# Two cross-attention layers with top-1 and top-2 mixture-of-experts feed-forward blocks

A Trainium2 kernel in Tile, and a series of changes to it. Each change is traced through the code, then its result is given.

The kernel handles 4096 tokens of width 256 as 32 tiles of 128 rows, through two layers of cross-attention and routed experts. Its emitters put small functions on a timeline with `at` and `core`; `emit` sorts them by time and calls them, and the framework derives semaphores and slot waits from the order of those calls. The Tensor engine multiplies fp16 high and low halves into PSUM, the Scalar and Vector engines evacuate and split, and the Pool engine does softmax arithmetic, `rstd` and indirect DMAs. In layer 1, `route` runs as a generator that `spread` advances one step per event, once for each round of `RG` = 8 tiles. Gates and normalization statistics go to `XN2` in DRAM, from which the experts gather rows before they scatter-add into the output.

## The inputs

The reference program's inputs, by name, type and shape:

~~~text
x: float32 [4, 1024, 256]
ctx_768: float32 [4, 64, 192]
mask_BxS2_bk0: bool [4, 64]
L0_xattn_W_q: float32 [256, 512]
L0_xattn_W_k: float32 [192, 512]
L0_xattn_W_v: float32 [192, 512]
L0_xattn_W_o: float32 [512, 256]
L0_xattn_b_o: float32 [256]
L0_ffn_Wr: float32 [256, 8]
L0_ffn_W1: float32 [8, 256, 1024]
L0_ffn_W2: float32 [8, 1024, 256]
L1_xattn_w_q: float32 [256, 1024]
L1_xattn_w_k: float32 [192, 1024]
L1_xattn_w_v: float32 [192, 1024]
L1_xattn_w_o: float32 [1024, 256]
L1_xattn_b_o: float32 [256]
L1_ffn_Wg: float32 [256, 8]
L1_ffn_W11: float32 [8, 256, 512]
L1_ffn_W12: float32 [8, 256, 512]
L1_ffn_W2: float32 [8, 512, 256]
~~~

## The kernel

This version passes the check below. Parts that the changes do not touch are left out, as marked.

~~~python
from contextlib import nullcontext
import concourse.bass as bass
import concourse.tile as tile
from concourse import mybir
from concourse.bass import ds
from concourse.masks import make_identity
F32 = mybir.dt.float32
F16 = mybir.dt.float16
BF16 = mybir.dt.bfloat16
I32 = mybir.dt.int32
U8 = mybir.dt.uint8
AF = mybir.ActivationFunctionType
ALU = mybir.AluOpType
AX = mybir.AxisListType
PSUM = bass.MemoryType.PSUM
DRAM = bass.MemoryType.DRAM
T = 4096
D = 256
NT = T // 128
E = 8
CAP = 640
HA = 384
MAXT = (2 * T + E * 127) // 128
G = 4
DX = D + 2
DV = D + E
XS = 640 // 128 + 1
RG = 8
WAVES = (2 * RG - E + 1, 2 * RG, 2 * RG, MAXT - 6 * RG + E - 1)
EPS = 1e-5
S_X = 2.0 ** 11
S_R = 2.0 ** 8
S_M = 2.0 ** 10
S_P = 2.0 ** 12
S_V = 2.0 ** 8
S_L = S_P * S_V
S_WR = S_L / S_R
S_A = 2.0 ** 10
# ... lines 39 to 43 left out
NEG = -(2.0 ** 100)
TM = {}
def tm(name, default):
    return TM.get(name, default)
class Net:
    def __init__(self, tc, a, out):
        self.tc, self.nc, self.a, self.out = tc, tc.nc, a, out
    def at(self, t, fn, *args):
        self.ev.append((t, len(self.ev), fn, args))
    def core(self, t, fn, *args):
        def go():
            with self.tc.issue_after(self.tail) if self.tail else nullcontext():
                self.tail = fn(*args).ins
        go.__name__ = fn.__name__
        self.at(t, go)
    def emit(self):
        ev, self.ev = self.ev, []
        for _, _, fn, args in sorted(ev, key=lambda x: x[:2]):
            fn(*args)
    def split(self, hi, lo, src, scale):
        nc = self.nc
        nc.scalar.activation(hi, src, AF.Copy, scale=scale)
        nc.vector.scalar_tensor_tensor(lo, src, scale, hi, ALU.mult, ALU.subtract)
    def mm3(self, out, pairs, first=True, last=True):
        nc = self.nc
        n = len(pairs)
        for i, (ah, al, bh, bl) in enumerate(pairs):
            nc.tensor.matmul(out, ah, bh, start=first and i == 0, stop=False)
            nc.tensor.matmul(out, ah, bl, start=False, stop=False)
            r = nc.tensor.matmul(out, al, bh, start=False, stop=last and i == n - 1)
        return r
    def pmm(self):
        return self.ps.tile([128, 512], F32, name="mm", tag="mm", bufs=3)
    def ptr(self):
        return self.ps.tile([128, 512], F32, name="tr", tag="tr", bufs=3)
    def pacc(self):
        return self.ps.tile([128, DV], F32, name="acc", tag="acc", bufs=2)
    def pair_rows(self, t, i):
        return t[i * 128:(i + 2) * 128, :].rearrange("(k p) d -> p k d", p=128)
    def consts(self, cp):
        nc = self.nc
        t = lambda shape, dt, name: cp.tile(shape, dt, name=name)
# ... lines 86 to 128 left out
    def ctx_setup(self, cp, st):
        nc = self.nc
        cx = st.tile([128, 2, 192], F32, name="cx")
        nc.sync.dma_start(cx, self.a["ctx_768"].rearrange("b k c -> (b k) c").rearrange("(r p) c -> p r c", p=128))
        self.cTh = cp.tile([96, 2, 256], F16, name="cTh")
        self.cTl = cp.tile([96, 2, 256], F16, name="cTl")
# ... lines 135 to 141 left out
    def router_setup(self, cp, st, w, name):
        nc = self.nc
        f = st.tile([128, 2, E], F32, name="wr" + name)
# ... lines 145 to 148 left out
        wr = cp.tile([128, 2, E], F32, name="wrc" + name)
        nc.vector.tensor_tensor(wr, f, ps[:, None, 0:E].to_broadcast([128, 2, E]), ALU.subtract)
        h = cp.tile([128, 2, E], F16, name="wrh" + name)
        l = cp.tile([128, 2, E], F16, name="wrl" + name)
        self.split(h, l, wr, S_WR)
        return wr, h, l
    def block_diagonal(self, st):
        self.bd = {}
        for n in ("kh", "kl", "vh", "vl"):
            t = self.bd[n] = st.tile([128, 4, 4, 2, 64], F16, name="bd" + n)
            self.nc.vector.memset(t[0:64, :, :, 1, :], 0.0)
            self.nc.vector.memset(t[64:128, :, :, 0, :], 0.0)
    def attn_setup(self, st, t0, dt, Mh, Ml, Vh, Vl, wq, wk, wv, wo, bo, wr, H, first=False):
        nc = self.nc
        kv, bd, s = {}, self.bd, {}
        def load():
            for n, w, shape in (("k", wk, [96, 2, 512]), ("q", wq, [128, 2, 512]), ("v", wv, [96, 2, 512]),
                                ("o", wo, [128, 4, 256])):
                f = s["f" + n] = st.tile(shape, F32, name="w" + n, tag="wf", bufs=4)
                nc.sync.dma_start(f, w.rearrange("(c p) n -> p c n", p=shape[0]))
            s["b"] = st.tile([1, DV], F32, name="bo", tag="bo")
            nc.sync.dma_start(s["b"][:, 0:D], bo[None, :])
            s["bc"] = st.tile([128, 2], F32, name="boc", tag="boc")
            nc.sync.dma_start(s["bc"], bo.rearrange("(c p) -> p c", p=128))
        def convert(n):
            for x in "hl":
                s[n + x] = st.tile([96, 2, 512], F16, name="w" + n + x, tag="w" + n + x)
            for c in range(2):
                self.split(s[n + "h"][:, c, :], s[n + "l"][:, c, :], s["f" + n][:, c, :], S_A)
        def convert_o():
            for x in "hl":
                s["o" + x] = st.tile([128, 4, DV], F16, name="wo" + x, tag="wo" + x)
                s["b" + x] = st.tile([1, DV], F16, name="bo" + x, tag="bo" + x)
            for j in (0, 2):
                self.split(s["oh"][:, j:j + 2, 0:D], s["ol"][:, j:j + 2, 0:D], s["fo"][:, j:j + 2, :], S_A)
        def woT(jj):
            if jj == 0:
                s["oT"] = st.tile([128, 4, 2, 128], F32, name="woT", tag="woT")
# ... lines 187 to 203 left out
        def wqT(jj):
            if jj == 0:
                for x in "hl":
                    s["q" + x] = st.tile([128, 4, 256], F16, name="wq" + x, tag="wq" + x)
            if True:
# ... lines 209 to 214 left out
                mq = st.tile([128, 2], F32, name="mq", tag="mq", bufs=2)
                nc.vector.tensor_reduce(mq, v, AX.X, ALU.add)
                qc = st.tile([128, 2, 256], F32, name="qc", tag="qc")
# ... lines 218 to 237 left out
        def m(j, c, b0):
            ps = self.pmm()
            cs = slice(c * 128, (c + 1) * 128)
            js = slice(j * 128, (j + 1) * 128)
            self.mm3(ps[:, b0 * 128:], [(s["qh"][:, j, cs], s["ql"][:, j, cs], f(bd["kh"][:, j, b0:]), f(bd["kl"][:, j, b0:]))])
            self.split(Mh[:, b0:, c, js], Ml[:, b0:, c, js], ps[:, b0 * 128:].rearrange("p (b n) -> p b n", n=128), sm)
        def m0(c):
            ps = self.pmm()
            cs = slice(c * 128, (c + 1) * 128)
            for j in range(4):
                self.mm3(ps[:, j * 128:(j + 1) * 128],
                         [(s["qh"][:, j, cs], s["ql"][:, j, cs], f(bd["kh"][:, j, 0:1]), f(bd["kl"][:, j, 0:1]))])
            self.split(Mh[:, 0, c, :], Ml[:, 0, c, :], ps, sm)
        def vo_mm(o, j, b, cs):
            f = lambda t: t[:, j, b].rearrange("p h k -> p (h k)")
            self.mm3(o, [(f(bd["vh"]), f(bd["vl"]), s["oh"][:, j, cs], s["ol"][:, j, cs])], last=False)
            nc.tensor.matmul(o, self.row64, s["bh"][:, cs], start=False, stop=False)
            nc.tensor.matmul(o, self.row64, s["bl"][:, cs], start=False, stop=True)
        def vr(j):
            ps = self.pacc()
            for b in range(4):
                vo_mm(ps[:, b * E:(b + 1) * E], j, b, slice(D, DV))
            self.split(Vh[:, :, j, D:], Vl[:, :, j, D:], ps[:, 0:4 * E].rearrange("p (b e) -> p b e", b=4), 1.0 / S_A)
        def vo(b, jj):
            ps = self.pmm()
            for j in range(2):
                vo_mm(ps[:, j * 256:(j + 1) * 256], 2 * jj + j, b, slice(0, D))
            js = slice(2 * jj, 2 * jj + 2)
            self.split(Vh[:, b, js, 0:D], Vl[:, b, js, 0:D], ps.rearrange("p (j n) -> p j n", j=2), 1.0 / S_A)
# ... lines 267 to 282 left out
        for j in range(4):
            for c in range(2):
                k = 2 * j + c
                if first:
                    at(0.8 + 0.1 * k, m, j, c, 1)
                    at((0.55 + 0.05 * c if j == 0 else 1.5 + 0.5 * j + 0.1 * c), vo, j, c)
                else:
                    at(0.4 + 0.04 * k, m, j, c, 0)
                    at(0.65 + 0.04 * k, vo, j, c)
            at(0.65 + 0.01 * j if first else 0.64 + 0.08 * j, vr, j)
    def stats(self, t, xs, mv, then=None):
        nc, s = self.nc, {}
        def stat():
            s["st"] = self.sp.tile([128, 2, 6], F32, name="lnst", tag="lnst", bufs=3)
            for k, x in enumerate(xs()):
                nc.vector.bn_stats(s["st"][:, k, :], x)
        def aggr():
            for k, m in enumerate(mv()):
                nc.vector.bn_aggr(m, s["st"][:, k, :])
            if then:
                then()
        self.at(t, stat)
        self.at(t + 0.4, aggr)
    def var_pair(self, t, xs, var):
        nc = self.nc
        def one(k):
            j = self.sp.tile([128, D], BF16, name="junk", tag="junk", bufs=1)
            nm = self.sp.tile([128, 1], F32, name="lnnm", tag="lnnm", bufs=2)
            nc.scalar.activation(j, xs()[k], AF.Copy, scale=-(D ** -1.5), accum_out=nm)
            nc.scalar.activation(j, xs()[k], AF.Square, scale=D ** -0.5, bias=nm, accum_out=var()[:, k:k + 1])
        self.at(t, one, 0)
        self.at(t + 0.5, one, 1)
    def rstd(self, out, var, scale):
        nc = self.nc
        nc.gpsimd.tensor_scalar(out, var, EPS, scale ** -2, ALU.add, ALU.mult)
        nc.gpsimd.tensor_tensor(out, out, self.mhalf[:, 0:out.shape[-1]], ALU.pow)
    def xT_pair(self, t, xn, out):
        nc, s = self.nc, {}
        def tr():
            s["ps"] = self.ptr()
            v = s["ps"].rearrange("p (c t n) -> p c t n", c=2, t=2)
            for k, x in enumerate(xn()):
                for c in range(2):
                    r = nc.tensor.transpose(v[:, c, k, :], x[:, c * 128:(c + 1) * 128], self.ident)
            return r
        f = lambda t: t.rearrange("p c t n -> p (c t n)")
        def hi():
            s["h"] = self.sp.tile([128, 2, 2, 128], F16, name="xTh", tag="xTh", bufs=4)
            nc.scalar.activation(f(s["h"]), s["ps"], AF.Copy, scale=S_R)
        def lo():
            l = self.sp.tile([128, 2, 2, 128], F16, name="xTl", tag="xTl", bufs=4)
            nc.vector.scalar_tensor_tensor(f(l), s["ps"], S_R, f(s["h"]), ALU.mult, ALU.subtract)
            out(s["h"], l)
# ... lines 336 to 338 left out
    def attn_unit(self, a, t, x, rs, m, bias, acc, first, last, wr=None, lg=None, res=None, fused=False):
        nc, s = self.nc, {}
        flat = lambda t: t.rearrange("p h k -> p (h k)")
        def sim():
            s["sim"] = self.pmm()
            (xh, xl), (Mh, Ml, _, _) = x(), m()
            r = self.mm3(s["sim"], [(xh[:, c, :], xl[:, c, :], Mh[:, c, :], Ml[:, c, :]) for c in range(2)],
                         last=bias is None)
            if bias is not None:
                r = nc.tensor.matmul(s["sim"], self.onesb, bias(), start=False, stop=True)
            return r
        def mx():
            s["e"] = self.sp.tile([128, 8, 64], F32, name="e", tag="e", bufs=self.nbuf)
            nc.scalar.copy(flat(s["e"]), s["sim"])
            s["mx"] = self.sp.tile([128, 8], F32, name="mx", tag="mx", bufs=4)
            nc.vector.tensor_reduce(s["mx"], s["sim"].rearrange("p (h k) -> p h k", h=8), AX.X, ALU.max)
        def sub():
            nc.gpsimd.tensor_tensor(s["e"], s["e"], s["mx"][:, :, None].to_broadcast([128, 8, 64]), ALU.subtract)
        def exp():
            nc.scalar.activation(s["e"], s["e"], AF.Exp, scale=rs())
        def add():
            s["sm"] = self.sp.tile([128, 8], F32, name="sme", tag="sme", bufs=4)
            nc.vector.tensor_reduce(s["sm"], s["e"], AX.X, ALU.add)
            nc.vector.reciprocal(s["sm"], s["sm"])
        def mul():
            nc.gpsimd.tensor_tensor(s["e"], s["e"], s["sm"][:, :, None].to_broadcast([128, 8, 64]), ALU.mult)
        def tr():
            ef = flat(s["e"])
            s["pt"] = self.ptr()
            for j in range(4):
                r = nc.tensor.transpose(s["pt"][:, j * 128:(j + 1) * 128], ef[:, j * 128:(j + 1) * 128], self.ident)
            return r
        def hi():
            s["ph"] = self.sp.tile([128, 512], F16, name="ph", tag="ph", bufs=self.nbuf - 1)
            nc.scalar.activation(s["ph"], s["pt"], AF.Copy, scale=S_P)
        def lo():
            s["pl"] = self.sp.tile([128, 512], F16, name="pl", tag="pl", bufs=self.nbuf - 1)
            nc.vector.scalar_tensor_tensor(s["pl"], s["pt"], S_P, s["ph"], ALU.mult, ALU.subtract)
        def out():
            _, _, Vh, Vl = m()
            js = lambda j: slice(j * 128, (j + 1) * 128)
            mm = [(acc(), s["ph"][:, js(j)], s["pl"][:, js(j)], Vh[:, j, :], Vl[:, j, :]) for j in range(4)]
            if last:
                (xh, xl), (wh, wl) = x(), wr()
                mm[1:1] = [(acc()[:, D:], xh[:, c, :], xl[:, c, :], wh[:, c, :], wl[:, c, :]) for c in range(2)]
            for i, (o, ah, al, bh, bl) in enumerate(mm):
                r = self.mm3(o, [(ah, al, bh, bl)], first=first and i == 0, last=last and i == len(mm) - 1)
            return r
        def evac():
            if fused:
                nc.vector.scalar_tensor_tensor(res(), acc()[:, 0:D], 1.0 / S_L, res(), ALU.mult, ALU.add)
            else:
                s["y"] = self.sp.tile([128, D], F32, name="ao", tag="ao", bufs=2)
                nc.scalar.activation(s["y"], acc()[:, 0:D], AF.Copy, scale=1.0 / S_L)
            nc.vector.tensor_copy(lg(), acc()[:, D:])
        def resid():
            nc.gpsimd.tensor_tensor(res(), s["y"], res(), ALU.add)
        for n, dt, fn in (("sim", 0.0, sim), ("mx", 1.5, mx), ("sub", 2.3, sub), ("exp", 3.5, exp), ("add", 4.2, add),
                          ("mul", 5.2, mul), ("tr", 8.9, tr), ("hi", 9.5, hi), ("lo", 10.1, lo), ("out", 13.1, out)):
            (self.core if n in ("sim", "tr", "out") else self.at)(t + tm(a + n, dt), fn)
        if last:
            self.at(t + tm(a + "evac", 14.6), evac)
            if not fused:
                self.at(t + tm(a + "resid", 15.0), resid)
    def spread(self, t, dt, gen):
        gen = gen()
        done = [False]
        def step():
            if not done[0]:
                try:
                    next(gen)
                except StopIteration:
                    done[0] = True
        for k in range(70):
            self.at(t + k * dt, step)
        def finish():
            for _ in gen:
                pass
        self.at(t + 70 * dt, finish)
    def first_max(self, r, L, tag, oh=None):
        nc, rp = self.nc, self.rp
        B = [128, RG, E]
        mx = rp.tile([128, RG], F32, name="lmx" + tag, tag="lmx" + tag)
        nc.vector.tensor_reduce(mx, L, AX.X, ALU.max)
        yield
        eq = rp.tile(B, F32, name="eq", tag="eq")
# ... lines 425 to 434 left out
    def prefix(self, oh, carry):
        nc = self.nc
        cnt = self.pacc()[:, 0:RG * E].rearrange("p (t e) -> p t e", e=E)
        nc.tensor.matmul(cnt, self.triu, oh, start=True, stop=False)
        nc.tensor.matmul(cnt, self.ones, carry[:, None, :].to_broadcast([128, RG, E]), start=False, stop=False)
        for k in range(RG - 1):
            n = RG - 1 - k
            nc.tensor.matmul(cnt[:, k + 1:, :], self.ones, oh[:, k:k + 1, :].to_broadcast([128, n, E]),
                             start=False, stop=k == RG - 2)
        return cnt
    def count(self, oh, carry):
        nc = self.nc
        s = self.rp.tile([128, E], F32, name="cs", tag="cs")
        nc.vector.tensor_reduce(s, oh.rearrange("p t e -> p e t"), AX.X, ALU.add)
        nc.vector.tensor_tensor(carry, carry, s, ALU.add)
    def l0_attention(self, t0, P):
        nc, a = self.nc, self.a
        S = [dict() for _ in range(NT)]
        grp, lg = {}, {}
        xs = lambda i: grp[i // G][:, i % G, 0:D]
        mvx = lambda i: grp[i // G][:, i % G, D:DX]
        def load(g):
            grp[g] = self.sp.tile([128, G, DX], F32, name="xg", tag="xg", bufs=5)
            nc.sync.dma_start(grp[g][:, :, 0:D],
                              a["x"][g * G * 128:(g + 1) * G * 128, :].rearrange("(k p) d -> p k d", p=128))
        def var(i):
            if "v" not in S[i]:
                S[i]["v"] = self.sp.tile([128, 2], F32, name="lnv", tag="lnv", bufs=1)
            return S[i]["v"]
        def rs(i):
            r = self.sp.tile([128, 2], F32, name="lnrs", tag="lnrs", bufs=3)
            self.rstd(r, S[i]["v"], 1.0 / (S_R * S_M))
            for k in range(2):
                S[i + k]["rs"] = r[:, k:k + 1]
        def put(i, h, l):
            for k in range(2):
                S[i + k]["xT"] = (h[:, :, k, :], l[:, :, k, :])
        def acc(i):
            if "acc" not in S[i]:
                S[i]["acc"] = self.pacc()
            return S[i]["acc"]
        def store(i):
            nc.sync.dma_start(self.pair_rows(self.X1, i), grp[i // G][:, i % G:i % G + 2, :])
            nc.gpsimd.tensor_copy(self.mv1[:, i:i + 2, :], grp[i // G][:, i % G:i % G + 2, D:DX])
        def lgr(r):
            if r not in lg:
                lg[r] = self.rp.tile([128, RG, E], F32, name="lg", tag="lg", bufs=2)
            return lg[r]
# ... lines 483 to 502 left out
    def l0_route(self, lg, r):
        nc, rp = self.nc, self.rp
        B = [128, RG, E]
        R = dict(rv=rp.tile([128, RG], F32, name="rv", tag="rv"), oh=rp.tile(B, F16, name="oh", tag="oh"))
# ... lines 507 to 510 left out
        t3 = rp.tile(B, F32, name="t3", tag="t3")
        nc.vector.tensor_tensor(t3, cnt, oh, ALU.mult)
        yield
        pos = rp.tile([128, RG], F32, name="pos", tag="pos")
# ... lines 515 to 518 left out
        ge = rp.tile(B5, F32, name="ge5", tag="ge5")
        nc.vector.tensor_tensor(ge, pos[:, :, None].to_broadcast(B5), self.thr, ALU.is_gt)
        yield
        ch = rp.tile([128, RG], F32, name="ch", tag="ch")
        nc.vector.tensor_reduce(ch, ge, AX.X, ALU.add)
        yield
        lf = rp.tile([128, RG], F32, name="lf", tag="lf")
        nc.vector.scalar_tensor_tensor(lf, ch, -128.0, pos, ALU.mult, ALU.add)
        hf = rp.tile([128, RG], F32, name="hf", tag="hf")
# ... lines 528 to 537 left out
        t = lambda n: rp.tile([128, RG], F32, name=n, tag=n)
# ... lines 539 to 569 left out
    def l0_table(self):
        nc = self.nc
        ps = self.pacc()
        for t in range(NT):
            nc.tensor.matmul(ps[:, 0:E * XS], self.olo[:, t, :], self.ohi[:, t, :], start=t == 0, stop=t == NT - 1)
        nc.vector.tensor_scalar(self.gidx, ps[:, 0:E * XS], 2048.0, None, ALU.add)
    def l0_experts(self, t0, P, wp, hp):
        nc, a = self.nc, self.a
        half = (0, HA), (HA, CAP)
        X = [dict() for _ in range(E)]
        def weights(e):
            s = X[e]
            for x in "hl":
                s["w1" + x] = wp.tile([128, 2, 1024], F16, name="w1" + x, tag="w1" + x)
                s["w2" + x] = wp.tile([128, 8, D], F16, name="w2" + x, tag="w2" + x)
            w1 = a["L0_ffn_W1"][e].rearrange("(c p) n -> p c n", p=128)
            w2 = a["L0_ffn_W2"][e].rearrange("(f p) n -> p f n", p=128)
            for c in range(2):
                f = wp.tile([128, 1024], F32, name="wst", tag="wst", bufs=2)
                nc.sync.dma_start(f, w1[:, c, :])
                self.split(s["w1h"][:, c, :], s["w1l"][:, c, :], f, S_W0)
            for c in range(2):
                f = wp.tile([128, 4, D], F32, name="wst", tag="wst", bufs=2)
                nc.sync.dma_start(f, w2[:, 4 * c:4 * c + 4, :])
                self.split(s["w2h"][:, 4 * c:4 * c + 4, :], s["w2l"][:, 4 * c:4 * c + 4, :], f, S_W0)
        def gather(e):
            X[e]["xr"] = []
            for k in range(5):
                xr = hp.tile([128, DX], F32, name="exr", tag="exr", bufs=5)
# ... lines 599 to 602 left out
        def norm(e):
            for xr in X[e]["xr"]:
                rs = hp.tile([128, 1], F32, name="ers", tag="ers", bufs=5)
                self.rstd(rs, xr[:, D + 1:D + 2], 1.0)
                nc.vector.tensor_scalar(xr[:, 0:D], xr[:, 0:D], xr[:, D:D + 1], rs, ALU.subtract, ALU.mult)
        def xT(e):
            s = X[e]
            s["xh"] = hp.tile([128, 2, CAP], F16, name="exh", tag="exh")
            s["xl"] = hp.tile([128, 2, CAP], F16, name="exl", tag="exl")
# ... lines 612 to 621 left out
        def g1(e, q):
# ... lines 623 to 625 left out
            hh = s["hh", q] = hp.tile([128, 8, HA], F16, name="hh", tag="hh")
            hl = s["hl", q] = hp.tile([128, 8, HA], F16, name="hl", tag="hl")
# ... lines 628 to 634 left out
        def g2(e, q):
            s = X[e]
            lo, hi = half[q]
            for k in range((hi - lo) // 128):
                ks = slice(k * 128, (k + 1) * 128)
                acc = self.pacc()[:, 0:D]
                self.mm3(acc, [(s["hh", q][:, f, ks], s["hl", q][:, f, ks], s["w2h"][:, f, :], s["w2l"][:, f, :])
                               for f in range(8)])
                y = hp.tile([128, DX], F32, name="ey", tag="ey", bufs=2)
                nc.gpsimd.memset(y[:, D:], 0.0)
                nc.scalar.activation(y[:, 0:D], acc, AF.Copy, scale=1.0 / (S_H0 * S_W0))
                r0 = T + (E * HA + e * (CAP - HA) if q else e * HA) + k * 128
                nc.sync.dma_start(self.EO[r0:r0 + 128, :], y)
        order = [(e, q) for e in range(E - 2) for q in range(2)] + [(e, q) for q in range(2) for e in (E - 2, E - 1)]
        t, start = t0, {}
# ... lines 650 to 661 left out
    def l1_attention(self, U, K, vp):
        nc = self.nc
        S = [dict() for _ in range(NT)]
        grp, mv, rg, mg = {}, {}, {}, {}
        NBT = NT // 4
        xs = lambda i: grp[i // 2][:, i % 2, 0:D]
        mvx = lambda i: mvg(i // RG)[:, i % RG, 0:2]
        def mvg(r):
            if r not in mg:
                mg[r] = self.rp.tile([128, RG, 2 + E], F32, name="mg", tag="mg", bufs=2)
            return mg[r]
        def load_mv(b, u):
            t = []
            for n, src, shape in (("m1", self.M1, [128, 2, 512]), ("v1", self.V1, [128, 4, DV])):
                for i in range(2):
                    m = vp.tile(shape, F16, name=n + "hl"[i], tag=n + "hl"[i])
                    nc.sync.dma_start(m.rearrange("p c n -> p (c n)"), src[i, b, u])
                    t.append(m)
            mv[b, u] = t
        def load(g):
            grp[g] = self.sp.tile([128, 2, DX], F32, name="xg", tag="xg", bufs=5)
            nc.sync.dma_start(grp[g], self.pair_rows(self.X1, 2 * g))
        def gather(i):
            y = S[i]["gy"] = self.sp.tile([128, DX], F32, name="gy", tag="gy", bufs=3)
            nc.gpsimd.indirect_dma_start(
                out=y[:, :], out_offset=None, in_=self.EO[0:T + E * HA, :] if (i + 1) * 128 <= HA else self.EO,
                in_offset=bass.IndirectOffsetOnAxis(ap=self.crowi[:, i:i + 1], axis=0))
        def combine(i):
            y = S[i]["gy"][:, 0:D]
            nc.scalar.activation(y, y, AF.Identity, scale=self.cfac[:, i:i + 1], bias=self.cadd[:, i:i + 1])
            nc.vector.tensor_tensor(xs(i), xs(i), y, ALU.add)
        def var(i):
            if "v" not in S[i]:
                S[i]["v"] = self.sp.tile([128, 2], F32, name="lnv", tag="lnv", bufs=1)
            return S[i]["v"]
        def rs(i):
            r = self.sp.tile([128, 2], F32, name="lnrs", tag="lnrs", bufs=3)
            self.rstd(r, S[i]["v"], 1.0 / (S_R * S_M))
            for k in range(2):
                S[i + k]["rs"] = r[:, k:k + 1]
        def put(i, h, l):
            for k in range(2):
                S[i + k]["xT"] = (h[:, :, k, :], l[:, :, k, :])
        def acc(i):
            if "acc" not in S[i]:
                S[i]["acc"] = self.pacc()
            return S[i]["acc"]
        def rgr(r):
            if r not in rg:
                rg[r] = self.rp.tile([128, RG, E], F32, name="lg", tag="lg", bufs=2)
            return rg[r]
        def store(i):
            dst = self.out[i * 128:(i + 2) * 128, :]
            nc.sync.dma_start(self.pair_rows(self.XN2, i)[:, :, 0:D], grp[i // 2][:, :, 0:D])
            nc.sync.dma_start(dst.rearrange("(k p) d -> p k d", p=128), grp[i // 2][:, :, 0:D])
        def route(r):
            yield from self.l1_route(rgr(r), r, mvg(r)[:, :, 1], mvg(r)[:, :, 2:])
            nc.sync.dma_start(
                self.XN2[r * RG * 128:(r + 1) * RG * 128, D:].rearrange("(k p) d -> p k d", p=128), mvg(r))
        self.routed = []
        for i in range(NT):
# ... lines 723 to 729 left out
            if i % 2 == 0:
                self.at(t - 20, load, i // 2)
                self.xT_pair(t + tm("1xT", -4.0), lambda i=i: [xs(i), xs(i + 1)], lambda h, l, i=i: put(i, h, l))
                self.var_pair(t + tm("1var", -4.0), lambda i=i: [xs(i), xs(i + 1)], lambda i=i: var(i))
                self.at(t + tm("1rs", -1.0), rs, i)
            for u in range(2):
                self.attn_unit("1" if 2 * i + u < K else "2", t + u * P, lambda i=i: S[i]["xT"], lambda i=i: S[i]["rs"], lambda b=b, u=u: mv[b, u],
                               None, lambda i=i: acc(i), u == 0, u == 1, lambda: self.Wr1[1:],
                               lambda i=i: rgr(i // RG)[:, i % RG, :], lambda i=i: xs(i),
                               True)
            if i % 2 == 1:
                j = i - 1
                w = t + P + tm("1st", 16.0)
                self.stats(w, lambda j=j: [xs(j), xs(j + 1)], lambda j=j: [mvx(j), mvx(j + 1)], lambda j=j: store(j))
            if i % RG == RG - 1:
                edge = i == NT - 1
                dt = 0.1 if edge else tm("1rdt", 0.3)
                self.spread(w + 1 - 1.8 * edge, dt, lambda r=i // RG: route(r))
                self.routed.append(w + 1.2 - 1.8 * edge + 70 * dt)
    def l1_route(self, lg, r, var, gates):
        nc, rp = self.nc, self.rp
        B, B2 = [128, RG, E], [128, 2, RG, E]
        bc = lambda t: t[:, :, None].to_broadcast(B)
        oh2 = rp.tile(B2, F16, name="oh2", tag="oh2")
        rv2 = rp.tile([128, 2, RG], F32, name="rv2", tag="rv2")
        R = dict(oh=oh2[:, 0], rv=rv2[:, 0, :])
        yield from self.first_max(R, lg, "a")
        mx = R["mx"]
        l2 = rp.tile(B, F32, name="l2", tag="l2")
        nc.vector.scalar_tensor_tensor(l2, oh2[:, 0], NEG, lg, ALU.mult, ALU.add)
        yield
        R = dict(oh=oh2[:, 1], rv=rv2[:, 1, :])
        yield from self.first_max(R, l2, "b")
        oh = rp.tile(B, F16, name="oh12", tag="oh12")
        nc.vector.tensor_tensor(oh, oh2[:, 0], oh2[:, 1], ALU.add)
# ... lines 765 to 767 left out
        t3 = rp.tile(B2, F32, name="t3", tag="t3")
        nc.vector.tensor_tensor(t3, cnt[:, None, :, :].to_broadcast(B2), oh2, ALU.mult)
        yield
        pos = rp.tile([128, 2, RG], F32, name="pos", tag="pos")
# ... lines 772 to 774 left out
        si = rp.tile([128, 2, RG], I32, name="si", tag="si")
        nc.vector.tensor_scalar(si, pos, -1.0, None, ALU.add)
        yield
        hi = rp.tile([128, 2, RG], I32, name="shi", tag="shi")
        nc.vector.tensor_scalar(hi, si, 7, None, ALU.arith_shift_right)
        lo = rp.tile([128, 2, RG], I32, name="slo", tag="slo")
        nc.vector.tensor_scalar(lo, si, 127, None, ALU.bitwise_and)
        yield
        hf = rp.tile([128, 2, RG], F32, name="hf", tag="hf")
        nc.vector.scalar_tensor_tensor(hf, rv2, -float(T // 128), hi, ALU.mult, ALU.add)
        lf = rp.tile([128, 2, RG], F32, name="lf", tag="lf")
# ... lines 786 to 788 left out
        rs = rp.tile([128, RG], F32, name="rs3", tag="rs3")
        self.rstd(rs, var, 1.0)
        g.tensor_tensor(lg, lg, bc(mx), ALU.subtract)
        g.tensor_tensor(lg, lg, bc(rs), ALU.mult)
        yield
        nc.scalar.activation(lg, lg, AF.Exp, scale=1.0 / S_L)
        yield
        sm = rp.tile([128, RG], F32, name="pm", tag="pm")
        nc.vector.tensor_reduce(sm, lg, AX.X, ALU.add)
        yield
        nc.vector.reciprocal(sm, sm)
        yield
        g.tensor_tensor(lg, lg, bc(sm), ALU.mult)
        t4 = rp.tile(B, F32, name="t4", tag="t4")
        g.tensor_tensor(t4, lg, oh, ALU.mult)
        yield
        nc.vector.tensor_reduce(sm, t4, AX.X, ALU.add)
# ... lines 806 to 808 left out
        yield
        g.tensor_tensor(gates, t4, bc(sm), ALU.mult)
        yield
        acc = self.pacc()[:, 0:256]
        n = 0
        for k in range(RG):
            t = r * RG + k
            for i in range(2):
                ol = rp.tile([128, 128], F16, name="ol", tag="ol", bufs=4)
                nc.vector.tensor_scalar(ol, self.iota[:, 0:128], lf[:, i, k:k + 1], self.tokv1[:, t:t + 1],
                                        ALU.is_equal, ALU.mult)
                oi = rp.tile([128, 256], F16, name="oi", tag="oi", bufs=4)
                nc.vector.tensor_scalar(oi, self.iota_m, hf[:, i, k:k + 1], None, ALU.is_equal)
                nc.tensor.matmul(acc, ol, oi, start=n == 0, stop=n == 2 * RG - 1)
                n += 1
                yield
        nc.vector.tensor_tensor(self.tab1, self.tab1, acc, ALU.add)
    def l1_counts(self, rp, add):
        nc = self.nc
        ps = self.pacc()
        nc.tensor.matmul(ps[:, 0:E], self.ones, self.carry1, start=True, stop=True)
        ci = rp.tile([128, E], I32, name="ci", tag="ci")
        nc.vector.tensor_scalar(ci, ps[:, 0:E], float(add), None, ALU.add)
        nc.vector.tensor_scalar(ci, ci, 7, None, ALU.arith_shift_right)
        nt = rp.tile([128, E], F32, name="nt", tag="nt")
        nc.vector.tensor_copy(nt, ci)
        return nt
    def l1_plan(self, rp, n, nt, done, name, plan):
        nc, kp = self.nc, self.kp
        B = [128, n, E]
        end = rp.tile([128, E], F32, name="end", tag="end")
        nc.vector.tensor_tensor_scan(end, self.one8, nt, 0.0, ALU.mult, ALU.add)
        adj = rp.tile([128, E], F32, name="adj", tag="adj")
        nc.vector.tensor_tensor(adj, self.ebase, end, ALU.subtract)
        nc.vector.tensor_tensor(adj, adj, nt, ALU.add)
        if done is not None:
            nc.vector.tensor_tensor(adj, adj, done, ALU.add)
        it = self.iota_t[:, 0:n]
        ge = rp.tile(B, F32, name="ge", tag="ge")
        nc.vector.tensor_tensor(ge, it[:, :, None].to_broadcast(B), end[:, None, :].to_broadcast(B), ALU.is_ge)
        et = rp.tile([128, n], F32, name="et", tag="et")
        nc.vector.tensor_reduce(et, ge, AX.X, ALU.add)
        nc.vector.tensor_scalar(et, et, float(E - 1), None, ALU.min)
        etab = kp.tile([128, n], I32, name="etab" + name)
        nc.vector.tensor_copy(etab, et)
        ohE = kp.tile(B, F32, name="ohE" + name)
# ... lines 855 to 857 left out
        c = rp.tile([128, n], F32, name="c", tag="c")
# ... lines 859 to 863 left out
        t16 = rp.tile([128, 256], F16, name="t16", tag="t16")
        nc.vector.tensor_copy(t16, pt[:, 0:256])
        ps = self.pacc()
        for h in range(2):
            sel = rp.tile([128, n], F16, name="sel", tag="sel", bufs=2)
            nc.vector.tensor_scalar(sel, c, self.iota_p[:, h:h + 1], None, ALU.is_equal)
            nc.tensor.matmul(ps[:, 0:n], t16[:, h * 128:(h + 1) * 128], sel, start=h == 0, stop=h == 1)
        v = rp.tile([128, n], F32, name="v", tag="v")
        nc.vector.tensor_copy(v, ps[:, 0:n])
        occ = rp.tile([128, n], F32, name="occ", tag="occ")
        nc.vector.tensor_scalar(occ, v, 0.0, None, ALU.is_equal)
        g0 = rp.tile([128, n], F32, name="g0", tag="g0")
        nc.vector.tensor_scalar(g0, v, 0.0, None, ALU.is_gt)
        nc.vector.tensor_tensor(v, v, g0, ALU.subtract)
        pad = rp.tile([128, 1], F32, name="pad", tag="pad")
        nc.vector.tensor_scalar(pad, self.iota_p[:, 0:1], float(T - 2048), None, ALU.add)
        nc.vector.scalar_tensor_tensor(v, occ, pad[:, 0:1], v, ALU.mult, ALU.add)
        sidx = kp.tile([128, n], I32, name="sidx" + name)
        nc.vector.tensor_scalar(sidx, v, 2048.0, None, ALU.add)
        plan.update(etab=etab, sidx=sidx, ohE=ohE, end=end)
    def plan(self, w, plan):
# ... lines 885 to 889 left out
        if not last:
            d = self.rp.tile([128, E], F32, name="dn", tag="dn")
# ... lines 892 to 896 left out
            else:
                self.done = self.kp.tile([128, E], F32, name="done")
                nc.vector.tensor_copy(self.done, d)
    def l1_weights(self, st, e):
        nc, a, W = self.nc, self.a, self.W
        for n, w in (("1", a["L1_ffn_W11"]), ("2", a["L1_ffn_W12"])):
            f = st.tile([128, 2, 512], F32, name="lst", tag="wst", bufs=2)
            nc.sync.dma_start(f, w[e].rearrange("(c p) n -> p c n", p=128))
            self.split(W[n + "h"][:, e], W[n + "l"][:, e], f, S_W1)
        f = st.tile([128, 4, 256], F32, name="lst", tag="wst", bufs=2)
        nc.sync.dma_start(f, a["L1_ffn_W2"][e].rearrange("(j p) n -> p j n", p=128))
        self.split(W["oh"][:, e], W["ol"][:, e], f, S_W1)
    def l1_experts(self, times, hp, plan, src, out, deep=0):
        nc, W = self.nc, self.W
        n = len(times)
        S = [dict() for _ in range(n)]
        last = {}
        def reg(t):
            ld = lambda: nc.tensor.value_load(plan["etab"][0:1, t:t + 1], min_val=0, max_val=E - 1)
            if t - 3 in last:
                with self.tc.issue_after(last[t - 3].ins):
                    S[t]["e"] = ld()
            else:
                S[t]["e"] = ld()
        def w(t, k, i):
            return W[k][:, ds(S[t]["e"], 1), i, :].rearrange("p a n -> p (a n)")
        def gather(t):
            s = S[t]
            s["xr"] = hp().tile([128, DX + E], F32, name="gx", tag="gx", bufs=3 + deep)
            nc.gpsimd.indirect_dma_start(
                out=s["xr"][:, :], out_offset=None, in_=src,
                in_offset=bass.IndirectOffsetOnAxis(ap=plan["sidx"][:, t:t + 1], axis=0))
        def rstd(t):
            S[t]["rs"] = hp().tile([128, 1], F32, name="grs", tag="grs", bufs=3)
            self.rstd(S[t]["rs"], S[t]["xr"][:, D + 1:DX], 1.0)
        def norm(t):
            x = S[t]["xr"]
            nc.vector.tensor_scalar(x[:, 0:D], x[:, 0:D], x[:, D:D + 1], S[t]["rs"], ALU.subtract, ALU.mult)
        def xT(t):
            s = S[t]
            s["ps"] = self.ptr()
            for c in range(2):
                r = nc.tensor.transpose(s["ps"][:, c * 128:(c + 1) * 128], s["xr"][:, c * 128:(c + 1) * 128], self.ident)
            return r
        def xhi(t):
            s = S[t]
            s["xh"] = hp().tile([128, 256], F16, name="gxh", tag="gxh", bufs=3 + deep)
            nc.scalar.activation(s["xh"], s["ps"][:, 0:256], AF.Copy, scale=S_X)
        def xlo(t):
            s = S[t]
            s["xl"] = hp().tile([128, 256], F16, name="gxl", tag="gxl", bufs=3 + deep)
            nc.vector.scalar_tensor_tensor(s["xl"], s["ps"][:, 0:256], S_X, s["xh"], ALU.mult, ALU.subtract)
        def gate(t):
            s = S[t]
            s["g"] = hp().tile([128, 1], F32, name="gt", tag="gt", bufs=4)
            g8 = hp().tile([128, E], F32, name="g8", tag="g8", bufs=4)
            nc.vector.tensor_tensor(g8, s["xr"][:, DX:], plan["ohE"][:, t, :], ALU.mult)
            nc.vector.tensor_reduce(s["g"], g8, AX.X, ALU.add)
        js = lambda j: slice(j * 128, (j + 1) * 128)
        sc = 1.0 / (S_X * S_W1)
        def gv(t, k):
            s = S[t]
            s[k] = self.pmm()
            return self.mm3(s[k], [(s["xh"][:, js(c)], s["xl"][:, js(c)], w(t, k + "h", c), w(t, k + "l", c))
                                   for c in range(2)])
        def silu(t):
            s = S[t]
            s["s"] = hp().tile([128, 512], F32, name="gs", tag="gs", bufs=1 + deep)
            nc.scalar.activation(s["s"], s["1"], AF.Silu, scale=sc)
        def mul(t):
            s = S[t]
            s["h"] = hp().tile([128, 512], F32, name="gh", tag="gh", bufs=2 + deep)
            nc.vector.scalar_tensor_tensor(s["h"], s["2"], sc, s["s"], ALU.mult, ALU.mult)
        def hT(t):
            s = S[t]
            s["pt"] = self.ptr()
            for j in range(4):
                r = nc.tensor.transpose(s["pt"][:, js(j)], s["h"][:, js(j)], self.ident)
            return r
        def hhi(t):
            s = S[t]
            s["hh"] = hp().tile([128, 512], F16, name="ghh", tag="ghh", bufs=2 + deep)
            nc.scalar.activation(s["hh"], s["pt"], AF.Copy, scale=S_H1)
        def hlo(t):
            s = S[t]
            s["hl"] = hp().tile([128, 512], F16, name="ghl", tag="ghl", bufs=2 + deep)
            nc.vector.scalar_tensor_tensor(s["hl"], s["pt"], S_H1, s["hh"], ALU.mult, ALU.subtract)
        def g2(t):
            s = S[t]
            s["acc"] = self.pacc()[:, 0:D]
            last[t] = self.mm3(s["acc"], [(s["hh"][:, js(j)], s["hl"][:, js(j)], w(t, "oh", j), w(t, "ol", j))
                                          for j in range(4)])
            return last[t]
        def scatter(t):
            s = S[t]
            y = hp().tile([128, D], F32, name="gyo", tag="gyo", bufs=2 + deep)
            nc.vector.tensor_scalar(y, s["acc"], s["g"][:, 0:1], 1.0 / (S_H1 * S_W1), ALU.mult, ALU.mult)
            nc.gpsimd.indirect_dma_start(
                out=out, out_offset=bass.IndirectOffsetOnAxis(ap=plan["sidx"][:, t:t + 1], axis=0),
                in_=y[:, :], in_offset=None, compute_op=ALU.add)
# ... lines 997 to 1004 left out
    def build(self, upto=9):
# ... lines 1006 to 1008 left out
        def pool(name, bufs=1, side=None, **kw):
            pools.append(tc.alloc_tile_pool(name=name, bufs=bufs, side=side, **kw))
            return pools[-1]
        def free(*ps):
            for p in ps:
                pools.remove(p)
                p.release()
# ... lines 1016 to 1019 left out
    def phases(self, upto, pool, free):
# ... lines 1021 to 1023 left out
        self.EO = dp.tile([T + E * CAP, DX], F32, name="EO")
        self.X1 = self.EO[0:T, :]
        self.XN2 = dp.tile([T + 128, DX + E], F32, name="XN2")
        self.M1 = dp.tile([2, 4, 2, 128, 1024], F16, name="M1")
        self.V1 = dp.tile([2, 4, 2, 128, 4 * DV], F16, name="V1")
        self.ps = pool("ps", space=PSUM)
        kp = self.kp = pool("const", side="left", **sb)
        mv = pool("mv", 1, side="right", **sb)
        st = pool("stp", side="right", **sb)
        self.sp = pool("at0", side="left", **sb)
        self.rp = pool("rt0", side="left", **sb)
        mvt = lambda: (mv.tile([128, 4, 2, 512], F16, name="mh", tag="mh"),
                       mv.tile([128, 4, 2, 512], F16, name="ml", tag="ml"),
                       mv.tile([128, 4, 4, DV], F16, name="vh", tag="vh"),
                       mv.tile([128, 4, 4, DV], F16, name="vl", tag="vl"))
        self.Mh, self.Ml, self.Vh, self.Vl = mvt()
        self.consts(kp)
        self.block_diagonal(st)
        self.attn_setup(st, 0, tm("0sd", 18.0), self.Mh, self.Ml, self.Vh, self.Vl, a["L0_xattn_W_q"], a["L0_xattn_W_k"],
                        a["L0_xattn_W_v"], a["L0_xattn_W_o"], a["L0_xattn_b_o"], lambda: self.Wr0[0], 8, True)
        self.at(-11, self.ctx_setup, kp, st)
        def small():
            self.Wr0 = self.router_setup(kp, st, a["L0_ffn_Wr"], "0")
            self.Wr1 = self.router_setup(kp, st, a["L1_ffn_Wg"], "1")
            m8 = kp.tile([1, 4, 64], U8, name="m8")
            nc.scalar.dma_start(m8, a["mask_BxS2_bk0"][None, :, :])
            mb = kp.tile([1, 4, 64], F32, name="mb")
            nc.gpsimd.tensor_scalar(mb, m8, -NEG, NEG, ALU.mult, ALU.add)
            self.mbias = kp.tile([1, 4, 512], BF16, name="mbias")
            nc.gpsimd.tensor_copy(self.mbias.rearrange("o b (h k) -> o b h k", h=8),
                                  mb[:, :, None, :].to_broadcast([1, 4, 8, 64]))
            for n in ("carry0", "carry1"):
                setattr(self, n, kp.tile([128, E], F16, name=n))
                nc.vector.memset(getattr(self, n), 0.0)
            self.tab1 = kp.tile([128, 256], F32, name="tab1")
            nc.vector.memset(self.tab1, 0.0)
            self.crowi = kp.tile([128, NT], I32, name="crowi")
            self.cfac = kp.tile([128, NT], F32, name="cfac")
            self.cadd = kp.tile([128, NT], F32, name="cadd")
            self.mv1 = kp.tile([128, NT, 2], F32, name="mv1")
            self.gidx = kp.tile([128, E * XS], I32, name="gidx")
            zz = st.tile([128, DX + E], F32, name="zz")
            nc.gpsimd.memset(zz, 0.0)
            nc.scalar.dma_start(self.XN2[T:, :], zz)
            nc.scalar.dma_start(self.out[T:, :], zz[:, 0:D])
        self.at(-5, small)
        self.olo = self.rp.tile([128, NT, 128], F16, name="olo", bufs=1)
        self.ohi = self.rp.tile([128, NT, E * XS], F16, name="ohi", bufs=1)
# ... lines 1072 to 1074 left out
        self.l0_table()
        free(self.rp, self.sp)
        if upto < 2:
            return
        wp = pool("w0", 2, side="left", **sb)
        hp = pool("h0", 2, side="left", **sb)
        self.l0_experts(tm("0et", 22.0), tm("0eP", 26.0), wp, hp)
        def spill(u, t):
            for i in range(2):
                nc.sync.dma_start(self.M1[i, :, u].rearrange("b p n -> p b n"), t[i].rearrange("p b c n -> p b (c n)"))
                nc.sync.dma_start(self.V1[i, :, u].rearrange("b p n -> p b n"),
                                  t[2 + i].rearrange("p b j n -> p b (j n)"))
        for u in range(2):
# ... lines 1088 to 1093 left out
        def walloc():
            free(st, mv)
            w1 = pool("w1", side="right", **sb)
            self.W = W = {}
            for n in "12":
                for x in "hl":
                    W[n + x] = w1.tile([128, E, 2, 512], F16, name="w" + n + x)
            for x in "hl":
                W["o" + x] = w1.tile([128, E, 4, 256], F16, name="wo" + x)
# ... lines 1103 to 1108 left out
        if upto < 3:
            return
        hp = pool("h1", 2, side="left", **sb)
        self.rp = pool("rt1", side="left", **sb)
        vp = pool("vp1", 3, side="left", **sb)
        self.sp = pool("at1", side="left", **sb)
        self.nbuf = 3
        K = [int(tm(f"K{w}", 2 * RG * (w + 1) + (12, 7, 7)[w])) for w in range(3)] + [2 * NT]
# ... lines 1117 to 1126 left out
        for w in range(3):
            t, e = max(U[K[w]] + tm("ee", 0.0), self.routed[w] + 15.5), U[K[w + 1]] + tm("ee", 0.0) if w < 2 else end
            P = (e - t) / n[w]
# ... lines 1130 to 1136 left out
        def switch_pools():
            free(self.sp, vp)
            lp.append(pool("h2", 2, side="left", **sb))
# ... lines 1140 to 1144 left out
_INS = ["x", "ctx_768", "mask_BxS2_bk0", "L0_xattn_W_q", "L0_xattn_W_k", "L0_xattn_W_v", "L0_xattn_W_o",
        "L0_xattn_b_o", "L0_ffn_Wr", "L0_ffn_W1", "L0_ffn_W2", "L1_xattn_w_q", "L1_xattn_w_k", "L1_xattn_w_v",
        "L1_xattn_w_o", "L1_xattn_b_o", "L1_ffn_Wg", "L1_ffn_W11", "L1_ffn_W12", "L1_ffn_W2"]
def kernel(**inputs):
# ... lines 1149 to 1153 left out
    for name in _INS:
# ... lines 1155 to 1158 left out
        a[name] = nc.dram_tensor("in_" + name, v.shape, mybir.dt.from_np(v.dtype), kind="ExternalInput").ap()
    out = nc.dram_tensor("out_0", (T + 128, D), F32, kind="ExternalOutput").ap()
# ... lines 1161 to 1165 left out
~~~

## The check

Each version is built for the chip and then run in the instruction-level simulator with its race detector on. The run must end, and the outputs must be finite and agree with the reference within bounds. A version can fail by a data race (a PSUM bank conflict among them), a semaphore race, a deadlock, NaN or inf, wrong values, a read of memory that it has not written, or a refusal by the build. The simulator fills memory that was never written with NaN and refuses most reads of bytes that still belong to an earlier tile. Tile gives a tile its slot at its first write; tiles of one tag take their slots in the order in which the code first writes them, while other ready work may be reordered; a deadlock over slots is found when the kernel is built.

## Change 1, to the kernel above

~~~diff
--- before.py
+++ after.py
@@ -336,7 +336,7 @@
         self.core(t, tr)
         self.at(t + 0.7, hi)
         self.at(t + 1.3, lo)
-    def attn_unit(self, a, t, x, rs, m, bias, acc, first, last, wr=None, lg=None, res=None, fused=False):
+    def attn_unit(self, a, t, x, rs, m, bias, acc, first, last, wr=None, lg=None, res=None, cb=None):
         nc, s = self.nc, {}
         flat = lambda t: t.rearrange("p h k -> p (h k)")
         def sim():
@@ -385,10 +385,10 @@
                 r = self.mm3(o, [(ah, al, bh, bl)], first=first and i == 0, last=last and i == len(mm) - 1)
             return r
         def evac():
-            if fused:
-                nc.vector.scalar_tensor_tensor(res(), acc()[:, 0:D], 1.0 / S_L, res(), ALU.mult, ALU.add)
+            s["y"] = self.sp.tile([128, D], F32, name="ao", tag="ao", bufs=2)
+            if cb:
+                nc.scalar.activation(s["y"], acc()[:, 0:D], AF.Identity, scale=1.0 / S_L, bias=cb())
             else:
-                s["y"] = self.sp.tile([128, D], F32, name="ao", tag="ao", bufs=2)
                 nc.scalar.activation(s["y"], acc()[:, 0:D], AF.Copy, scale=1.0 / S_L)
             nc.vector.tensor_copy(lg(), acc()[:, D:])
         def resid():
@@ -398,8 +398,7 @@
             (self.core if n in ("sim", "tr", "out") else self.at)(t + tm(a + n, dt), fn)
         if last:
             self.at(t + tm(a + "evac", 14.6), evac)
-            if not fused:
-                self.at(t + tm(a + "resid", 15.0), resid)
+            self.at(t + tm(a + "resid", 15.0), resid)
     def spread(self, t, dt, gen):
         gen = gen()
         done = [False]
@@ -662,14 +661,10 @@
     def l1_attention(self, U, K, vp):
         nc = self.nc
         S = [dict() for _ in range(NT)]
-        grp, mv, rg, mg = {}, {}, {}, {}
+        grp, mv, rg = {}, {}, {}
         NBT = NT // 4
         xs = lambda i: grp[i // 2][:, i % 2, 0:D]
-        mvx = lambda i: mvg(i // RG)[:, i % RG, 0:2]
-        def mvg(r):
-            if r not in mg:
-                mg[r] = self.rp.tile([128, RG, 2 + E], F32, name="mg", tag="mg", bufs=2)
-            return mg[r]
+        mvx = lambda i: grp[i // 2][:, i % 2, D:DX]
         def load_mv(b, u):
             t = []
             for n, src, shape in (("m1", self.M1, [128, 2, 512]), ("v1", self.V1, [128, 4, DV])):
@@ -687,9 +682,7 @@
                 out=y[:, :], out_offset=None, in_=self.EO[0:T + E * HA, :] if (i + 1) * 128 <= HA else self.EO,
                 in_offset=bass.IndirectOffsetOnAxis(ap=self.crowi[:, i:i + 1], axis=0))
         def combine(i):
-            y = S[i]["gy"][:, 0:D]
-            nc.scalar.activation(y, y, AF.Identity, scale=self.cfac[:, i:i + 1], bias=self.cadd[:, i:i + 1])
-            nc.vector.tensor_tensor(xs(i), xs(i), y, ALU.add)
+            nc.vector.scalar_tensor_tensor(xs(i), S[i]["gy"][:, 0:D], self.cfac[:, i:i + 1], xs(i), ALU.mult, ALU.add)
         def var(i):
             if "v" not in S[i]:
                 S[i]["v"] = self.sp.tile([128, 2], F32, name="lnv", tag="lnv", bufs=1)
@@ -712,12 +705,14 @@
             return rg[r]
         def store(i):
             dst = self.out[i * 128:(i + 2) * 128, :]
-            nc.sync.dma_start(self.pair_rows(self.XN2, i)[:, :, 0:D], grp[i // 2][:, :, 0:D])
+            nc.sync.dma_start(self.pair_rows(self.XN2, i)[:, :, 0:DX], grp[i // 2])
             nc.sync.dma_start(dst.rearrange("(k p) d -> p k d", p=128), grp[i // 2][:, :, 0:D])
+            self.rstd(self.rs3[:, i:i + 2], grp[i // 2][:, :, D + 1], 1.0)
         def route(r):
-            yield from self.l1_route(rgr(r), r, mvg(r)[:, :, 1], mvg(r)[:, :, 2:])
+            gates = self.rp.tile([128, RG, E], F32, name="gates", tag="gates")
+            yield from self.l1_route(rgr(r), r, gates)
             nc.sync.dma_start(
-                self.XN2[r * RG * 128:(r + 1) * RG * 128, D:].rearrange("(k p) d -> p k d", p=128), mvg(r))
+                self.XN2[r * RG * 128:(r + 1) * RG * 128, DX:].rearrange("(k p) d -> p k d", p=128), gates)
         self.routed = []
         for i in range(NT):
             t, P = U(2 * i), U(2 * i + 1) - U(2 * i)
@@ -736,7 +731,7 @@
                 self.attn_unit("1" if 2 * i + u < K else "2", t + u * P, lambda i=i: S[i]["xT"], lambda i=i: S[i]["rs"], lambda b=b, u=u: mv[b, u],
                                None, lambda i=i: acc(i), u == 0, u == 1, lambda: self.Wr1[1:],
                                lambda i=i: rgr(i // RG)[:, i % RG, :], lambda i=i: xs(i),
-                               True)
+                               lambda i=i: self.cadd[:, i:i + 1])
             if i % 2 == 1:
                 j = i - 1
                 w = t + P + tm("1st", 16.0)
@@ -746,7 +741,7 @@
                 dt = 0.1 if edge else tm("1rdt", 0.3)
                 self.spread(w + 1 - 1.8 * edge, dt, lambda r=i // RG: route(r))
                 self.routed.append(w + 1.2 - 1.8 * edge + 70 * dt)
-    def l1_route(self, lg, r, var, gates):
+    def l1_route(self, lg, r, gates):
         nc, rp = self.nc, self.rp
         B, B2 = [128, RG, E], [128, 2, RG, E]
         bc = lambda t: t[:, :, None].to_broadcast(B)
@@ -786,10 +781,8 @@
         nc.vector.tensor_copy(lf, lo)
         yield
         g = nc.gpsimd
-        rs = rp.tile([128, RG], F32, name="rs3", tag="rs3")
-        self.rstd(rs, var, 1.0)
         g.tensor_tensor(lg, lg, bc(mx), ALU.subtract)
-        g.tensor_tensor(lg, lg, bc(rs), ALU.mult)
+        g.tensor_tensor(lg, lg, bc(self.rs3[:, r * RG:(r + 1) * RG]), ALU.mult)
         yield
         nc.scalar.activation(lg, lg, AF.Exp, scale=1.0 / S_L)
         yield
@@ -1061,6 +1054,7 @@
             self.cfac = kp.tile([128, NT], F32, name="cfac")
             self.cadd = kp.tile([128, NT], F32, name="cadd")
             self.mv1 = kp.tile([128, NT, 2], F32, name="mv1")
+            self.rs3 = kp.tile([128, NT], F32, name="rs3")
             self.gidx = kp.tile([128, E * XS], I32, name="gidx")
             zz = st.tile([128, DX + E], F32, name="zz")
             nc.gpsimd.memset(zz, 0.0)
~~~

The change moves `cadd` from `combine` to the bias of `evac`, puts the L1 statistics in `grp`, and computes `rs3` per pair in `store`. Two things are to be checked: whether scores, variances and router logits taken from `xs(i)` do not depend on `cadd`, and whether every column of `rs3` is written before `l1_route` reads it, the last round included.

`combine` now adds only `gy` times `cfac`. `cadd[:, i:i + 1]`, one value c for all 256 columns of a row, joins in `evac` through `bias=cb()`, and `resid` adds `y` to `res()`. In `var_pair`, c would move `x` times `D ** -0.5` by c/16 and `nm` by -256c/4096, which cancels. `xT_pair` transposes uncentred rows and `attn_unit` applies only `rs()`, so the mean removal sits in the weights, as the subtraction of `ps` in `wr` shows for the logits and `mq` beside `qc` in `wqT` suggests for the scores; c times a column that sums to zero is absent from scores and logits. `evac` (14.6) and `resid` (15.0) precede `stat` (16.0), so statistics and stores see the full row.

`store` runs inside `aggr` at `w + 0.4`, after `bn_aggr`, for 16 pairs of two columns: all 32 of `rs3`. Ordinary rounds start at `w + 1`. The last starts at `w - 0.8`, but reads `rs3` only at the step where the kernel above reads `var`. That `var` needs the same `aggr` event, and the kernel passes a check that exposes unwritten bytes. Event times and yields are unchanged, so the columns are written.

Verdict: it passes the check.

Result: the version passed the check.

## Change 2, to the kernel above

~~~diff
--- before.py
+++ after.py
@@ -715,7 +715,9 @@
             nc.sync.dma_start(self.pair_rows(self.XN2, i)[:, :, 0:D], grp[i // 2][:, :, 0:D])
             nc.sync.dma_start(dst.rearrange("(k p) d -> p k d", p=128), grp[i // 2][:, :, 0:D])
         def route(r):
-            yield from self.l1_route(rgr(r), r, mvg(r)[:, :, 1], mvg(r)[:, :, 2:])
+            rs = self.rp.tile([128, RG], F32, name="rs3", tag="rs3")
+            self.rstd(rs, mvg(r)[:, :, 1], 1.0)
+            yield from self.l1_route(rgr(r), r, rs, mvg(r)[:, :, 2:])
             nc.sync.dma_start(
                 self.XN2[r * RG * 128:(r + 1) * RG * 128, D:].rearrange("(k p) d -> p k d", p=128), mvg(r))
         self.routed = []
~~~

The change makes `route` allocate an `rs3` tile, fill it with `rstd` and pass it to `l1_route` in place of the variance. Two things are to be checked: whether `l1_route` uses its third argument as what `route` now passes, and whether the two `rs3` tiles of one round can both get a slot in `self.rp`.

`l1_route` still names its third parameter `var` and still executes `self.rstd(rs, var, 1.0)`. What `route` now passes is a tile that has already been through `rstd`. The argument is therefore treated as a variance although it is an inverse deviation.

Both tiles ask `self.rp` for `tag="rs3"` without `bufs`. That pool is `pool("rt1", side="left", **sb)`, and `pool` defaults to `bufs=1`: one slot. In the first round `route` writes its tile and takes the slot, which comes free only after that tile's last reader. The last reader is the `nc.gpsimd.tensor_scalar` of the second `rstd`, where `var` is the first tile and `out` is the second. This is also the second tile's first write, so it needs a slot before it can run. The instruction waits for the slot and the slot waits for the instruction: two live tiles, one slot.

The doubled `rstd` would also spoil the gates, and the last round would read `mg` at `w - 0.8`, before `aggr` at `w + 0.4`. Both need a run, while the circle over `rs3` stops the build.

Verdict: it deadlocks.

Result: the version deadlocked.

~~~text
DeadlockException: Deadlock detected!
Tile m1h_9004 (needed by I-9005, InstDMACopy from kernel.py::678) is waiting for a slot of tag 'm1h' (without tag= or offset=, a tile's tag is its name) of pool 'vp1' (bufs=3); all of that tag's slots are held by m1h_7653, m1h_7712, m1h_8931.
Tile m1l_9006 (needed by I-9007, InstDMACopy from kernel.py::678) is waiting for a slot of tag 'm1l' (without tag= or offset=, a tile's tag is its name) of pool 'vp1' (bufs=3); all of that tag's slots are held by m1l_7655, m1l_7714, m1l_8933.
Tile v1h_9008 (needed by I-9009, InstDMACopy from kernel.py::678) is waiting for a slot of tag 'v1h' (without tag= or offset=, a tile's tag is its name) of pool 'vp1' (bufs=3); all of that tag's slots are held by v1h_7657, v1h_7716, v1h_8935.
[cut]
~~~

## Change 3, to the kernel above

~~~diff
--- before.py
+++ after.py
@@ -715,7 +715,9 @@
             nc.sync.dma_start(self.pair_rows(self.XN2, i)[:, :, 0:D], grp[i // 2][:, :, 0:D])
             nc.sync.dma_start(dst.rearrange("(k p) d -> p k d", p=128), grp[i // 2][:, :, 0:D])
         def route(r):
-            yield from self.l1_route(rgr(r), r, mvg(r)[:, :, 1], mvg(r)[:, :, 2:])
+            rs = self.rp.tile([128, RG], F32, name="rs3", tag="rs3")
+            self.rstd(rs, mvg(r)[:, :, 1], 1.0)
+            yield from self.l1_route(rgr(r), r, rs, mvg(r)[:, :, 2:])
             nc.sync.dma_start(
                 self.XN2[r * RG * 128:(r + 1) * RG * 128, D:].rearrange("(k p) d -> p k d", p=128), mvg(r))
         self.routed = []
@@ -746,7 +748,7 @@
                 dt = 0.1 if edge else tm("1rdt", 0.3)
                 self.spread(w + 1 - 1.8 * edge, dt, lambda r=i // RG: route(r))
                 self.routed.append(w + 1.2 - 1.8 * edge + 70 * dt)
-    def l1_route(self, lg, r, var, gates):
+    def l1_route(self, lg, r, rs, gates):
         nc, rp = self.nc, self.rp
         B, B2 = [128, RG, E], [128, 2, RG, E]
         bc = lambda t: t[:, :, None].to_broadcast(B)
@@ -786,8 +788,6 @@
         nc.vector.tensor_copy(lf, lo)
         yield
         g = nc.gpsimd
-        rs = rp.tile([128, RG], F32, name="rs3", tag="rs3")
-        self.rstd(rs, var, 1.0)
         g.tensor_tensor(lg, lg, bc(mx), ALU.subtract)
         g.tensor_tensor(lg, lg, bc(rs), ALU.mult)
         yield
~~~

The change moves the `rs3` tile and its `rstd` call from the middle of `l1_route` to the start of `route`, and passes the result in. Two things are to be checked: whether `rs3` keeps its slot from `rstd` until the multiply of `lg`, and whether all variance columns of `mg` are written before the first step of `route`, in the last round too.

Each round now creates one `rs3` tile in `route`, and `l1_route` creates none. Pool `rt1` gives the tag one slot. The tile's last reader is `g.tensor_tensor(lg, lg, bc(rs), ALU.mult)`, and a slot is not released before its last reader, so the value stays in place until the multiply.

`rstd` reads `mvg(r)[:, :, 1]`, the variance of all eight tiles of the round. These columns are written by `bn_aggr` in `aggr`, at `w + 0.4` for the round's last pair. An ordinary round starts `route` at `w + 1`, after that event. In the last round `edge` is true and `spread` starts at `w + 1 - 1.8`, that is `w - 0.8`. Its first `next(gen)` runs straight through `rstd`, so the read is emitted before `aggr` of tiles 30 and 31.

Entries 6 and 7 of that `mg` tile are then unwritten. The tag has two slots for four rounds, so the bytes still belong to an earlier round's `mg`, and the read is refused. A chip would take a stale variance for those 256 tokens.

Verdict: it reads memory that it has not written, or goes out of bounds.

Result: the version read memory that it had not written, or went out of bounds.

~~~text
RuntimeError: Attempt to read data for sbuf tensor mg_12240 (id: 1742) accessed memory that's potentially conflicting with
  - mg_8439 (line 671, 
~~~
